# A change to a kernel

A Trainium2 kernel in raw Bass. Each change is traced through the code before it is run; then its result is given, and at the end why.

## The inputs

From the reference program:

~~~python
kernel_name = 'mk_sandwich_d1_jaxref_r8_140a74'
~~~

The reference program's inputs, by name, type and shape:

~~~text
L0_attn_x: float32 [2, 1024, 128]
L0_attn_wq: float32 [128, 1024]
L0_attn_wk_down: float32 [128, 64]
L0_attn_wv_down: float32 [128, 64]
L0_attn_wk_up: float32 [32, 128]
L0_attn_wv_up: float32 [32, 128]
L0_attn_wo: float32 [1024, 128]
L0_ffn_gate_weight: float32 [32, 128]
L0_ffn_gate_bias: float32 [32]
L0_ffn_w_gate: float32 [32, 128, 64]
L0_ffn_w_up: float32 [32, 128, 64]
L0_ffn_w_down: float32 [32, 64, 128]
L0_ffn_shared_w_gate: float32 [128, 64]
L0_ffn_shared_w_up: float32 [128, 64]
L0_ffn_shared_w_down: float32 [64, 128]
L0_ffn_anchor_w_gate: float32 [16, 128, 32]
L0_ffn_anchor_w_up: float32 [16, 128, 32]
L0_ffn_anchor_w_down: float32 [16, 32, 128]
~~~

## The kernel

This version passes the check below. Parts that the changes do not touch are left out, as marked.

~~~python
from contextlib import ExitStack
import concourse.bass as bass
from concourse import mybir
ACT = mybir.ActivationFunctionType
ALU = mybir.AluOpType
AX = mybir.AxisListType
F32 = mybir.dt.float32
F32R = mybir.dt.float32r
BF16 = mybir.dt.bfloat16
U32 = mybir.dt.uint32
P = 128
B, T, D = 2, 1024, 128
HEADS, GROUPS, HD, LAT = 8, 2, 128, 32
REP = HEADS // GROUPS
CH = 512
TPC = CH // P
CPB = T // CH
NCH = B * CPB
NT = B * T // P
SCALE = HD ** -0.5
EPS = 1e-5
QROWS = 3 * LAT
SHIFTS = 2
KROWS = QROWS + SHIFTS
MASK = -1e30
E, EI = 32, 64
L, LI = 16, 32
SI = 64
EG, ETOP, GTOP = 4, 6, 2
# ... lines 30 to 39 left out
CHUNKS = [(b, c if b == 0 else CPB - 1 - c) for b in range(B) for c in range(CPB)]
CHUNK = [CPB * b + c for b, c in CHUNKS]
# ... lines 42 to 45 left out
QRING = 3
HRING = 3
# ... lines 48 to 50 left out
ROUTED = {k: n for n, k in enumerate(k for k in range(NU) if k % MT != SHARED)}
# ... lines 52 to 55 left out
def pack(cols):
    return 4 if cols == P else 2 if cols == 2 * P else 1
# ... lines 58 to 64 stand in the diff
    return out
def p1_cols(ev):
    _, n, i, j, h, wide = ev
# ... lines 68 to 73 stand in the diff
PE_DEPTH = 17
DMA_TRIP = 200
class Order:
    def __init__(self):
        self.steps = {}
        self.bank = {}
        self.before = {}
    def step(self, engine, ev, cost, rank, *after, bank=0, until=None):
        assert ev not in self.steps, ev
        self.steps[ev] = (engine, cost, rank, [a for a in after if a], bank, until)
    def settle(self):
        steps = self.steps
        left = {ev: len(set(s[3])) for ev, s in steps.items()}
        next_of = {}
# ... lines 88 to 94 stand in the diff
        for ev in steps:
            if not left[ev]:
# ... lines 97 to 107 left out
        while any(ready.values()):
            best = None
            for engine, found in ready.items():
                options = []
                for ev in found:
                    _, _, rank, after, width, _ = steps[ev]
# ... lines 114 to 122 left out
            at, _, ev = best
            assert at < 1 << 60, ev
            engine, cost, _, _, width, _ = steps[ev]
# ... lines 126 to 141 left out
def plan():
    o = Order()
    step = o.step
    def chunk_of(n):
# ... lines 146 to 164 stand in the diff
        step("PE", ("kproj", c), 70, rank, ("xT_lo", c), ("wkv_split",), bank=1, until=("k_lo", c))
        step("ACT", ("k_hi", c), 60, rank, ("kproj", c), fed.get(c - 1) and ("k_dma", c - 1))
# ... lines 167 to 169 left out
        step("ACT", ("v_copy", c), 45, rank + 0.3, ("vproj", c))
        fed[c] = True
# ... lines 172 to 183 stand in the diff
            rank = n + 0.9 * x / len(steps) + 0.9
# ... lines 185 to 191 stand in the diff
        step("ACT", ("shift_copy", n), 60, n + 1, ("shift", n), n >= 2 and ("s_dma", n - 2))
        step("SP", ("s_dma", n), 60, n + 1, ("shift_copy", n))
        steps = p2_steps(n)
        for x, ev in enumerate(steps):
            _, _, kt, j, w = ev
# ... lines 197 to 203 stand in the diff
                on, okt = KT_AT[old]
                done = ("ones", on, okt) if okt % 2 == 0 else ("add", on, okt, 1)
# ... lines 206 to 218 left out
    for m in range(NCH):
        rank = GROUPS * m + 3.6
# ... lines 221 to 228 left out
        pace = PACE if m else 0
        step("DVE", ("post_mom2", m), 126, rank, ("post_add", m))
# ... lines 231 to 239 stand in the diff
                 r == 16 and prior and ("post_cwT", m - 1))
        step("PE", ("post_cwT", m), 45, rank + pace * ROUTE_STEPS, ("route", m, ROUTE_STEPS - 1), bank=1, until=("cwT_copy", m))
        step("ACT", ("cwT_copy", m), 45, rank + pace * ROUTE_STEPS, ("post_cwT", m), prior and ("cwb", 0, m - 1), prior and ("cwb", 1, m - 1))
        for part in range(2):
# ... lines 244 to 251 left out
    last_exp = ("exp", *p2_steps(NB - 1)[-1][1:])
    for k in range(NU):
        m, t = divmod(k, MT)
        rank = 100 + k
# ... lines 256 to 270 left out
        rank = 100 + MT * m + MT + 1
# ... lines 272 to 280 left out
KT = {at: k for k, at in enumerate(KT_AT)}
PLACED, PLAN = plan()
# ... lines 283 to 302 stand in the diff
H_LO = count("DVE", "lo")
RSTD = count("POOL", "xn_rstd", "post_rstd", "post_rstd2", "fin_rstd")
ADD = count("POOL", "add")
MUL = count("POOL", "mul")
WSPLIT = count("POOL", "wsplit")
LN = {ev: k for k, ev in enumerate(MOM)}
# ... lines 309 to 315 stand in the diff
            return ctx.enter_context(nc.sbuf_tensor(name, shape, dt))
        def sem(name):
            return ctx.enter_context(nc.semaphore(name))
        x_sb = sb("x_sb", [P, NT, D])
        xT_hi = sb("xT_hi", [P, NT * P], F32R)
        xT_lo = sb("xT_lo", [P, NT * P], F32R)
        kst = sb("kst", [P, GROUPS, B * T], F32R)
        qst = sb("qst", [P, QRING, REP, CH], F32R)
        v_sb = sb("v_sb", [P, NT, GROUPS * LAT])
        q_hi = sb("q_hi", [P, CH], F32R)
        q_lo = sb("q_lo", [P, CH], F32R)
        ylat = sb("ylat", [P, GROUPS, CH])
        w_hi = sb("w_hi", [P, 2, MT, P], F32R)
        w_lo = sb("w_lo", [P, 2, MT, P], F32R)
# ... lines 330 to 340 stand in the diff
        gwT_hi = sb("gwT_hi", [P, E], F32R)
        gwT_lo = sb("gwT_lo", [P, E], F32R)
        bias = sb("bias", [P, E])
        ident = sb("ident", [P, P])
# ... lines 345 to 349 left out
        cwb = sb("cwb", [P, 2, 2, CH])
        anchor_lo = sb("anchor_lo", [P, L])
        lower = sb("lower", [P, EG, EG])
        half = sb("half", [P, 1])
# ... lines 354 to 360 left out
        mv = sb("mv", [P, len(MOM), TPC, 2])
        var_eps = sb("var_eps", [P, len(MOM), TPC])
        neg_mean = sb("neg_mean", [P, len(MOM), TPC])
        rstd = sb("rstd", [P, len(MOM), TPC])
        offset = sb("offset", [P, len(MOM), TPC])
        normed_x = sb("normed_x", [P, TPC, D])
# ... lines 367 to 374 left out
        rank = sb("rank", [P, TPC, EG])
# ... lines 376 to 390 left out
        h_hi = sb("h_hi", [P, HRING, CH], F32R)
        h_lo = sb("h_lo", [P, HRING, CH], F32R)
        oT = sb("oT", [P, KTBUF * REP - 3 * HRING, CH])[:, 0, :]
# ... lines 394 to 399 stand in the diff
        total = ctx.enter_context(nc.psum_tensor("total", [P, CH], F32))
        def bank(ev):
            return ps[:, BANK[ev], :]
# ... lines 403 to 406 left out
        def rows_of(c):
            return x_sb[:, TPC * c:TPC * c + TPC, :]
# ... lines 409 to 416 stand in the diff
        gu_w_in = sem("gu_w_in")
        down_w_in = sem("down_w_in")
        k_in = [sem(f"k_in{c}") for c in range(NCH)]
        q_in = [sem(f"q_in{r}") for r in range(QRING)]
        shift_in = [sem(f"shift_in{r}") for r in range(QRING)]
        y_stored = sem("y_stored")
        filled = sem("filled")
# ... lines 424 to 426 left out
        mom_ready = sem("mom_ready")
# ... lines 428 to 434 stand in the diff
        copied = sem("copied")
        hi_ready = sem("hi_ready")
        lo_ready = sem("lo_ready")
# ... lines 438 to 458 left out
        x_rows = x.rearrange("b t d -> (b t) d").rearrange("(n p) d -> p n d", p=P)
# ... lines 460 to 462 left out
        def _(sp):
            def load_inner(experts, anchors, *shared):
                sp.dma_start(w_raw[:, 0:ET, :], experts.rearrange("p (t c) -> p t c", c=P)).then_inc(gu_w_in, 16)
                sp.dma_start(w_raw[:, ET:ET + LT, :], anchors.rearrange("p (t c) -> p t c", c=P)).then_inc(gu_w_in, 16)
                for r, part in enumerate(shared):
                    sp.dma_start(w_raw[:, SHARED, SI * r:SI * r + SI], part).then_inc(gu_w_in, 16)
# ... lines 469 to 476 stand in the diff
                        sp.wait_ge(misc_full, max(MISC["am",], MISC["am2",]))
                        load_inner(w_gate, anchor_w_gate, shared_w_up, shared_w_gate)
                    elif a == 1:
                        sp.wait_ge(split_done, len(WSPLITS))
# ... lines 481 to 510 left out
        def _(pool):
            links = [0]
            def link(ins):
                links[0] += 1
                ins.then_inc(pool_link, 1)
                pool.wait_ge(pool_link, links[0])
            link(nc.gpsimd.memset(ident[:], 0.0))
            nc.gpsimd.affine_select(out=ident[:], in_=ident[:], compare_op=ALU.not_equal, fill=1.0, base=0,
                                    pattern=[[-1, P]], channel_multiplier=1).then_inc(identity, 1)
# ... lines 520 to 526 stand in the diff
                    nc.gpsimd.tensor_scalar(neg_mean[:, k], mv[:, k, :, 0], -1.0, None, ALU.mult)
                    link(nc.gpsimd.tensor_scalar(var_eps[:, k], mv[:, k, :, 1], EPS, None, ALU.add))
                    link(nc.gpsimd.tensor_tensor(rstd[:, k], var_eps[:, k], half[:].to_broadcast([P, TPC]), ALU.pow))
                    nc.gpsimd.tensor_tensor(offset[:, k], neg_mean[:, k], rstd[:, k], ALU.mult).then_inc(rstd_ready, 1)
# ... lines 531 to 562 left out
                    pool.wait_ge(exp_ready, max(EXP["exp", *e[1:]] for e in p2_steps(n) if e[2] == kt and e[3] // 2 <= part))
# ... lines 564 to 572 left out
                elif kind == "wsplit":
                    _, a, t = ev
# ... lines 575 to 591 left out
                elif kind == "mul":
# ... lines 593 to 595 left out
                    if t == 0:
                        pool.wait_ge(copied, max(COPIED["cwb_copy", part, m] for part in range(2)))
                    nc.gpsimd.tensor_tensor(silu[:, k % HRING, :], silu[:, k % HRING, :], cwb[:, m % 2, t // ET, :], ALU.mult).then_inc(scaled_ready, 1)
        @block.scalar
        def _(act):
# ... lines 601 to 620 stand in the diff
                            act.wait_ge(misc_full, MISC["post_T", ev[1] - 1])
                    elif kind == "post_nrm2":
                        src = rows_of(CHUNK[ev[1]])
                    else:
                        src = tiles(bank(("fin_T", ev[1])))
# ... lines 626 to 631 left out
                    last.then_inc(normed_ready, 1)
                elif kind in ("xT_hi", "post_T_hi"):
                    c = ev[1] if kind == "xT_hi" else CHUNK[ev[1]]
# ... lines 635 to 653 stand in the diff
                    nc.scalar.activation(m_sb[:].rearrange("p g d -> p (g d)"), bank(("am2",))[:, 0:GROUPS * D], ACT.Copy).then_inc(copied, 1)
                elif kind == "v_copy":
                    c = ev[1]
                    act.wait_ge(misc_full, MISC["vproj", c])
# ... lines 658 to 665 left out
                elif kind == "exp":
                    _, n, kt, j, w = ev
                    k = KT[n, kt]
                    full = ("p2", *ev[1:])
                    cols = CH - first_col(n, kt)
# ... lines 671 to 710 left out
                elif kind == "hi":
                    k = ev[1]
                    rows = P if k in ROUTED else SI
# ... lines 714 to 724 left out
        def _(dve):
            links = [0]
            def link(ins):
                links[0] += 1
                ins.then_inc(vec_link, 1)
                dve.wait_ge(vec_link, links[0])
            def moments(ev, src):
# ... lines 732 to 737 left out
                last.then_inc(mom_ready, 1)
            def halves(dst_hi, dst_lo, src):
                link(nc.vector.tensor_copy(dst_hi, src))
# ... lines 741 to 763 stand in the diff
                    nc.vector.tensor_tensor(xT_lo[:, cols_of(c)], bank((kind[:-3], ev[1])), xT_hi[:, cols_of(c)].bitcast(F32), ALU.subtract).then_inc(lo_ready, 1)
                elif kind == "k_lo":
                    c = ev[1]
                    dve.wait_ge(hi_ready, HI["k_hi", c])
                    nc.vector.tensor_tensor(k_lo[:], bank(("kproj", c))[0:GROUPS * LAT], k_hi[:].bitcast(F32), ALU.subtract).then_inc(lo_ready, 1)
# ... lines 769 to 771 left out
                    nc.vector.tensor_tensor(q_lo[:], bank(("proj", n)), q_hi[:].bitcast(F32), ALU.subtract).then_inc(lo_ready, 1)
                elif kind == "max":
                    _, n, i, j, h, w = ev
# ... lines 775 to 805 left out
                    moments(ev, tiles(bank(("post_out", ev[1]))))
# ... lines 807 to 811 left out
                    moments(ev, tiles(bank(("fin_T", ev[1]))))
# ... lines 813 to 883 left out
                elif kind == "h":
                    k = ev[1]
                    rows = P if k in ROUTED else SI
# ... lines 887 to 893 left out
                elif kind == "lo":
                    k = ev[1]
                    rows = P if k in ROUTED else SI
# ... lines 897 to 899 left out
        def _(pe):
            def bank_turn(ev):
                for user in BEFORE[ev]:
                    kind = user[0]
                    if kind == "p1":
                        pe.wait_ge(max_ready, MAX["max", *user[1:]])
                    elif kind == "p2":
                        pe.wait_ge(exp_ready, EXP["exp", *user[1:]])
                    elif kind in ("xT", "post_T"):
                        pe.wait_ge(lo_ready, LO[kind + "_lo", user[1]])
                    elif kind == "kproj":
                        pe.wait_ge(lo_ready, LO["k_lo", user[1]])
# ... lines 912 to 918 stand in the diff
                        pe.wait_ge(copied, COPIED["v_copy", user[1]])
                    elif kind == "shift":
                        pe.wait_ge(copied, COPIED["shift_copy", user[1]])
                    elif kind == "post_logits":
                        pe.wait_ge(copied, COPIED["post_tanh", user[1]])
                    elif kind == "post_cwT":
                        pe.wait_ge(copied, COPIED["cwT_copy", user[1]])
                    elif kind == "cwb":
                        pe.wait_ge(copied, COPIED["cwb_copy", *user[1:]])
                    elif kind == "post_out":
                        pe.wait_ge(normed_ready, NORMED["post_nrm", user[1]])
                    elif kind == "fin_T":
                        pe.wait_ge(normed_ready, NORMED["fin_nrm", user[1]])
                    elif kind == "g":
                        pe.wait_ge(silu_ready, SILU["silu", user[1]])
                    else:
                        pe.wait_ge(h_lo_ready, H_LO["lo", user[1]])
            def three(dst, lhs, rhs):
                nc.tensor.matmul(dst, lhs[0], rhs[0], start=True, stop=False)
# ... lines 938 to 955 stand in the diff
                        g, j = h // REP, h % REP
                        last = nc.tensor.matmul(bank(ev)[LAT * j:LAT * j + LAT, D * g:D * g + D], smallT[:, E:E + LAT], wo_sb[:, h, :], start=True, stop=True)
                    last.then_inc(misc_full, 1)
# ... lines 959 to 964 stand in the diff
                    last.then_inc(misc_full, 1)
                elif kind == "kproj":
                    c = ev[1]
                    pe.wait_ge(wkv_ready, 1)
                    pe.wait_ge(lo_ready, LO["xT_lo", c])
                    bank_turn(ev)
                    three(bank(ev), (wkv_hi[:], wkv_lo[:]), (xT_hi[:, cols_of(c)], xT_lo[:, cols_of(c)])).then_inc(misc_full, 1)
                elif kind == "vproj":
# ... lines 973 to 977 left out
                    for t in range(TPC):
                        cols = slice(CH * c + P * t, CH * c + P * t + P)
                        last = three(bank(ev)[:, GROUPS * LAT * t:GROUPS * LAT * (t + 1)], (xT_hi[:, cols], xT_lo[:, cols]), (wkv_hi[:, wv], wkv_lo[:, wv]))
                    last.then_inc(misc_full, 1)
                elif kind == "proj":
                    n = ev[1]
# ... lines 984 to 999 stand in the diff
                    keys = p1_cols(ev)
# ... lines 1001 to 1007 left out
                elif kind == "shift":
# ... lines 1009 to 1013 left out
                    last.then_inc(misc_full, 1)
                elif kind == "p2":
                    _, n, kt, j, w = ev
                    b, c, g = BLOCKS[n]
# ... lines 1018 to 1023 stand in the diff
                    last = nc.tensor.matmul(s, kst[0:KROWS, g, at:at + P], qst[0:KROWS, n % QRING, j:j + w, CH - cols:CH], start=True, stop=not diag)
# ... lines 1025 to 1027 left out
                elif kind == "pv":
                    _, n, kt = ev
                    b, c, g = BLOCKS[n]
                    cols = slice(first_col(n, kt), CH)
                    pe.wait_ge(exp_ready, max(EXP["exp", *e[1:]] for e in p2_steps(n) if e[2] == kt))
# ... lines 1033 to 1040 left out
                elif kind == "ones":
                    _, n, kt = ev
                    cols = slice(first_col(n, kt), CH)
# ... lines 1044 to 1050 left out
                elif kind == "post_out":
# ... lines 1052 to 1057 left out
                            last = nc.tensor.matmul(bank(ev)[:, D * t:D * t + D], ylat[:, g, P * t:P * t + P], m_sb[:, g, :], start=(g == 0), stop=(g == GROUPS - 1))
                    last.then_inc(misc_full, 1)
# ... lines 1060 to 1065 stand in the diff
                        last = three(bank(ev)[:, E * t:E * t + E], (xT_hi[:, cols], xT_lo[:, cols]), (gwT_hi[:], gwT_lo[:]))
                    last.then_inc(misc_full, 1)
# ... lines 1068 to 1074 left out
                elif kind == "cwb":
                    _, part, m = ev
# ... lines 1077 to 1080 left out
                elif kind == "g":
                    k = ev[1]
                    m, t = divmod(k, MT)
                    cols = cols_of(CHUNK[m])
# ... lines 1085 to 1090 left out
                elif kind == "u":
                    k = ev[1]
                    m, t = divmod(k, MT)
                    cols = cols_of(CHUNK[m])
# ... lines 1095 to 1097 left out
                elif kind == "down":
                    k = ev[1]
                    m, t = divmod(k, MT)
                    rows = P if k in ROUTED else SI
# ... lines 1102 to 1110 left out
                elif kind == "fin_T":
                    m = ev[1]
                    pe.wait_ge(copied, COPIED["fin_copy", m])
                    bank_turn(ev)
# ... lines 1115 to 1123 stand in the diff
    from concourse.bass_utils import run_bass_kernel_spmd
    def inner(w, q):
# ... lines 1126 to 1130 left out
    laid = {
# ... lines 1132 to 1141 left out
        "ffn_w_down": lambda w: outer(w, EQ),
        "ffn_anchor_w_down": lambda w: outer(w, LQ),
# ... lines 1144 to 1152 stand in the diff
    build(nc, *args)
    r = run_bass_kernel_spmd(nc, [arrays], core_ids=[0])
    return r.results[0]["result"]
~~~

## The check

Each version is built for the chip and then run in the instruction-level simulator with its race detector on. The run must end, and the outputs must be finite and agree with the reference within bounds. A version can fail by a data race, a semaphore race, a deadlock, NaN or inf, wrong values, a read of memory that it has not written, or a refusal by the build. The simulator fills memory that was never written with NaN and refuses most reads of bytes that still belong to an earlier tile. The race detector takes semaphore waits and drains, with what follows from them, as order. Queue order serves between TensorE's matmuls and transposes, except in the row-tile case below; on another engine it does not order a compute instruction's write after an earlier compute instruction's read, whatever the distance. It also counts as data races, when nothing orders them, two engines on one PSUM bank and 32-partition quadrant, reads included; two matmuls from different row tiles of one tiling mode into one bank and quadrant; and two Pool instructions in which different Q7 cores both read or both write the same 16 partitions, the cores being counted from each operand's start partition. A wait on an engine's compute instruction covers its earlier compute instructions. Most reads of SBUF or PSUM bytes last written under another tensor's name are refused, padding included.

## Change 1, to the kernel above

~~~diff
--- before.py
+++ after.py
@@ -58,7 +58,7 @@
 def p1_steps(n):
     c = BLOCKS[n][1]
     out = []
-    for i in range(TPC):
+    for i in range(TPC) if n else reversed(range(TPC)):
         own = pack(P * (i + 1))
         out += [("p1", n, i, j, 0, 1) for j in range(REP) if c]
         out += [("p1", n, i, j, c, own) for j in range(0, REP, own)]
@@ -68,6 +68,7 @@
     return CH if h < BLOCKS[n][1] else P * (i + 1)
 def p2_steps(n):
     return [("p2", n, kt, j, w) for kt in range(kts(n)) for w in [pack(CH - first_col(n, kt))] for j in range(0, REP, w)]
+WARM = 14
 LATE = 82
 PACE = 0.5
 HOP = 10
@@ -88,7 +89,7 @@
         for ev, s in steps.items():
             for a in set(s[3]):
                 next_of.setdefault(a, []).append(ev)
-        end, lists = {}, {"PE": [], "DVE": [], "ACT": [], "POOL": [], "SP": []}
+        end, lists = {}, {"PE": [], "DVE": [], "ACT": [], "POOL": [], "SP": [], "landing": []}
         free = dict.fromkeys(lists, 0)
         ready = {e: [] for e in lists}
         users = [None] * BANKS
@@ -146,19 +147,50 @@
         b, c, _ = BLOCKS[n]
         return CPB * b + c
     step("SP", ("x_load",), 320, 0)
-    step("ACT", ("w_load",), 460, 0)
-    step("POOL", ("consts",), 220, 1.2, ("xn_rstd", 0))
-    step("DVE", ("wkv_split",), 70, 1.05, ("w_load",))
-    step("PE", ("am",), 250, 1.6, ("w_load",), bank=1, until=("a_split",))
-    step("PE", ("am2",), 150, 5, ("w_load",), bank=1, until=("m_copy",))
-    step("DVE", ("a_split",), 150, 1.5, ("am",))
-    step("ACT", ("m_copy",), 45, 5, ("am2",))
+    step("ACT", ("w_load",), 100, 0)
+    step("landing", ("small_in",), 300, 0)
+    step("landing", ("x_first",), 60, 0.1)
+    step("landing", ("wq_landed",), 200, 0.2)
+    step("landing", ("late_in",), 500, 0.3)
+    step("PE", ("warm",), 560, 0)
+    step("POOL", ("consts",), 220, 0)
+    step("DVE", ("unit_rows",), 180, 4.5, ("xT_lo", 1))
+    step("DVE", ("up_scale",), 15, 0.5, ("small_in",))
+    step("POOL", ("wk3",), 80, 0.5, ("small_in",))
+    step("DVE", ("wkv_split",), 55, 1.3, ("small_in",))
+    step("PE", ("am",), 180, 1.05, ("wq_landed",), ("up_scale",), bank=1, until=("a_lo",))
+    step("ACT", ("a3_hi",), 45, 1.05, ("am",))
+    step("DVE", ("a3_lo",), 45, 1.05, ("a3_hi",))
+    step("ACT", ("a_hi",), 38, 1.55, ("a3_lo",))
+    step("DVE", ("a_lo",), 45, 1.55, ("a_hi",))
+    step("DVE", ("gw_split",), 40, 4, ("small_in",))
+    step("PE", ("am2",), 110, 1.78, ("late_in",), bank=1, until=("m_copy",))
+    step("ACT", ("m_copy",), 45, 1.78, ("am2",))
+    step("DVE", ("xn_mom", 0), 150, 1, ("x_first",))
+    step("POOL", ("xn_rstd", 0), 110, 0, ("xn_mom", 0))
+    step("DVE", ("xn_nrm0",), 75, 1, ("xn_rstd", 0))
+    step("ACT", ("xn_nrm", 0), 75, 1, ("xn_rstd", 0))
+    step("PE", ("xT", 0), 50, 1, ("xn_nrm", 0), ("xn_nrm0",), bank=1, until=("xT_lo", 0))
+    step("ACT", ("xT_hi", 0), 60, 1, ("xT", 0))
+    step("DVE", ("xT_lo", 0), 69, 1, ("xT_hi", 0))
+    step("PE", ("vproj", 0), 140, 2.3, ("xT_lo", 0), ("wkv_split",), bank=1, until=("v_copy", 0))
+    step("ACT", ("v_copy", 0), 45, 2.3, ("vproj", 0))
+    for g in range(GROUPS):
+        rank = 1.85 if g else 0.7
+        step("PE", ("k0", g), 70, rank, ("xT_lo", 0), ("wk3",), bank=1, until=("k0_lo", g))
+        step("ACT", ("k0_hi", g), 60, rank, ("k0", g))
+        step("DVE", ("k0_lo", g), 69, rank, ("k0_hi", g))
+    for j in range(REP):
+        rank = 0.75 + 0.02 * j
+        step("PE", ("q0", j), 70, rank, ("xT_lo", 0), ("a3_lo",), bank=1, until=("q0_lo", j))
+        step("ACT", ("q0_hi", j), 60, rank, ("q0", j))
+        step("DVE", ("q0_lo", j), 69, rank, ("q0_hi", j))
     fed = {}
-    for c in range(NCH):
-        rank = 1 if c == 0 else 2.2 if c == 1 else c + 1.5
-        step("DVE", ("xn_mom", c), 126, rank, ("x_load",), fed.get(c - 1) and ("xn_nrm", c - 1))
+    for c in range(1, NCH):
+        rank = 2.2 if c == 1 else c + 1.5
+        step("DVE", ("xn_mom", c), 126, rank, ("late_in",), ("xn_nrm", c - 1), ("xT_lo", 0) if c == 1 else ("q0_lo", REP - 1))
         step("POOL", ("xn_rstd", c), 170, rank, ("xn_mom", c))
-        step("ACT", ("xn_nrm", c), 165, rank, ("xn_rstd", c), fed.get(c - 1) and ("xT", c - 1))
+        step("ACT", ("xn_nrm", c), 165, rank, ("xn_rstd", c), ("xT", c - 1), c == 1 and ("q0_hi", REP - 1))
         step("PE", ("xT", c), 110, rank, ("xn_nrm", c), bank=1, until=("xT_lo", c))
         step("ACT", ("xT_hi", c), 60, rank, ("xT", c))
         step("DVE", ("xT_lo", c), 69, rank, ("xT_hi", c))
@@ -172,12 +204,13 @@
     for n in range(NB):
         b, c, g = BLOCKS[n]
         m = chunk_of(n)
-        rank = n + 0.2 if n else 1.7
-        step("PE", ("proj", n), 70, rank, ("xT_lo", m), ("a_split",), bank=1, until=("q_lo", n))
-        step("ACT", ("q_hi", n), 60, rank, ("proj", n), n >= 1 and ("q_dma", n - 1))
-        step("DVE", ("q_lo", n), 69, rank, ("q_hi", n), n >= 1 and ("q_dma", n - 1))
-        step("SP", ("q_dma", n), 180, rank, ("q_lo", n), n >= QRING and p2_steps(n - QRING)[-1])
-        ks = [("k_dma", CPB * b + cc) for cc in range(c + 1)]
+        rank = n + 0.2 if n > 1 else 1.8
+        if n:
+            step("PE", ("proj", n), 70, rank, ("xT_lo", m), ("a_lo",), bank=1, until=("q_lo", n))
+            step("ACT", ("q_hi", n), 60, rank, ("proj", n), n >= 2 and ("q_dma", n - 1))
+            step("DVE", ("q_lo", n), 69, rank, ("q_hi", n), n >= 2 and ("q_dma", n - 1))
+            step("SP", ("q_dma", n), 180, rank, ("q_lo", n), n >= QRING and p2_steps(n - QRING)[-1])
+        ks = [("k_dma", CPB * b + cc) if CPB * b + cc else ("k0_lo", g) for cc in range(c + 1)]
         vs = [("v_copy", CPB * b + cc) for cc in range(c + 1)]
         steps = p1_steps(n)
         for x, ev in enumerate(steps):
@@ -185,7 +218,8 @@
             _, _, i, j, h, wide = ev
             cols = p1_cols(ev)
             peak = ("max", *ev[1:])
-            step("PE", ev, wide * max(19, cols * 23 // CH) + 16 * (h == c), rank, ("q_dma", n), *ks, ("consts",), bank=1, until=peak)
+            qs = [("q_dma", n)] if n else [("q0_lo", jj) for jj in range(j, j + wide)]
+            step("PE", ev, wide * max(19, cols * 23 // CH) + 16 * (h == c), rank, *qs, *ks, ("consts",), bank=1, until=peak)
             step("DVE", peak, 15 + wide * cols * 104 // 1000, rank, ev, n >= 2 and ("nm_split", n - 2))
         step("DVE", ("nm_split", n), 45, n + 1, *[("max", *ev[1:]) for ev in steps], n >= 1 and ("shift", n - 1))
         step("PE", ("shift", n), 60, n + 1, ("nm_split", n), bank=1, until=("shift_copy", n))
@@ -197,7 +231,7 @@
             rank = n + 2 + x / len(steps)
             cols = CH - first_col(n, kt)
             diag = kt >= TPC * c
-            step("PE", ev, max(19, cols * w * 23 // CH) + 16 * diag, rank, ("s_dma", n), bank=1, until=("exp", *ev[1:]))
+            step("PE", ev, max(19, cols * w * 23 // CH) + 16 * diag, rank, ("s_dma", n), b and ("unit_rows",), bank=1, until=("exp", *ev[1:]))
             old = KT[n, kt] - KTBUF
             done = None
             if old >= 0:
@@ -231,9 +265,9 @@
         step("POOL", ("post_rstd2", m), 170, rank, ("post_mom2", m))
         step("ACT", ("post_nrm2", m), 165, rank, ("post_rstd2", m))
         step("PE", ("post_T", m), 110, rank, ("post_nrm2", m), bank=1, until=("post_T_lo", m))
-        step("ACT", ("post_T_hi", m), 60, rank, ("post_T", m), ("proj", GROUPS * m + 1), ("vproj", CHUNK[m]), ("kproj", CHUNK[m]))
+        step("ACT", ("post_T_hi", m), 60, rank, ("post_T", m), ("proj", GROUPS * m + 1), ("vproj", CHUNK[m]), ("kproj", CHUNK[m]) if CHUNK[m] else ("k0", GROUPS - 1))
         step("DVE", ("post_T_lo", m), 69, rank, ("post_T_hi", m))
-        step("PE", ("post_logits", m), 130, rank, ("post_T_lo", m), ("a_split",), bank=1, until=("post_tanh", m))
+        step("PE", ("post_logits", m), 130, rank, ("post_T_lo", m), ("gw_split",), bank=1, until=("post_tanh", m))
         step("ACT", ("post_tanh", m), 28, rank, ("post_logits", m), prior and ("route", m - 1, 0))
         for r in range(ROUTE_STEPS):
             step("DVE", ("route", m, r), ROUTE_COST[r], rank + pace * r, ("route", m, r - 1) if r else ("post_tanh", m), r == 0 and ("tables",),
@@ -283,20 +317,20 @@
 BANK, BEFORE = PLACED.bank, PLACED.before
 def count(engine, *kinds):
     return {ev: k + 1 for k, ev in enumerate(e for e in PLAN[engine] if e[0] in kinds)}
-MISC = count("PE", "xT", "kproj", "vproj", "proj", "am", "am2", "shift", "post_out", "post_T", "post_logits", "post_cwT", "cwb", "fin_T")
+MISC = count("PE", "xT", "k0", "q0", "kproj", "vproj", "proj", "am", "am2", "shift", "post_out", "post_T", "post_logits", "post_cwT", "cwb", "fin_T")
 SCORES = count("PE", "p1", "p2")
 PV = count("PE", "pv")
 ONES = count("PE", "ones")
 G = count("PE", "g")
 U = count("PE", "u")
 DOWN = count("PE", "down")
-HI = count("ACT", "xT_hi", "k_hi", "q_hi", "post_T_hi")
+HI = count("ACT", "xT_hi", "a3_hi", "a_hi", "k0_hi", "q0_hi", "k_hi", "q_hi", "post_T_hi")
 NORMED = count("ACT", "xn_nrm", "post_nrm", "post_nrm2", "fin_nrm")
 COPIED = count("ACT", "m_copy", "v_copy", "shift_copy", "cwT_copy", "cwb_copy", "post_tanh", "fin_copy")
 EXP = count("ACT", "exp")
 SILU = count("ACT", "silu")
 H_HI = count("ACT", "hi")
-LO = count("DVE", "xT_lo", "k_lo", "q_lo", "post_T_lo")
+LO = count("DVE", "xT_lo", "a3_lo", "a_lo", "k0_lo", "q0_lo", "k_lo", "q_lo", "post_T_lo")
 MAX = count("DVE", "max")
 MOM = count("DVE", "xn_mom", "post_mom", "post_mom2", "fin_mom")
 H = count("DVE", "h")
@@ -309,7 +343,9 @@
 MOM_OF = {"xn_rstd": "xn_mom", "post_rstd": "post_mom", "post_rstd2": "post_mom2", "fin_rstd": "fin_mom",
           "xn_nrm": "xn_mom", "post_nrm": "post_mom", "post_nrm2": "post_mom2", "fin_nrm": "fin_mom"}
 RSTD_OF = {"xn_nrm": "xn_rstd", "post_nrm": "post_rstd", "post_nrm2": "post_rstd2", "fin_nrm": "fin_rstd"}
-def build(nc, x, wq, wk_down, wv_down, wk_up, wv_up, wo, gate_weight, gate_bias, w_gate, w_up, w_down,
+def q_landed(n):
+    return 16 * 3 * (n // QRING + (n % QRING > 0))
+def build(nc, x, wq, small, wo, gate_bias, w_gate, w_up, w_down,
           shared_w_gate, shared_w_up, shared_w_down, anchor_w_gate, anchor_w_up, anchor_w_down, out):
     with ExitStack() as ctx:
         def sb(name, shape, dt=F32):
@@ -330,11 +366,9 @@
         with nc.sbuf_tensor("k_hi", [GROUPS * LAT, CH], F32R) as k_hi, nc.sbuf_tensor("k_lo", [GROUPS * LAT, CH], F32R) as k_lo:
             pass
         wd_hi = sb("wd_hi", [P, MT, D], F32R)
-        wkv = sb("wkv", [P, P])
+        small_w = sb("small_w", [P, P + 3 * E])
         wkv_hi = sb("wkv_hi", [P, P], F32R)
         wkv_lo = sb("wkv_lo", [P, P], F32R)
-        smallT = sb("smallT", [P, 3 * E])
-        a_s = sb("a_s", [P, HEADS * LAT])
         a_hi = sb("a_hi", [P, HEADS * LAT], F32R)
         a_lo = sb("a_lo", [P, HEADS * LAT], F32R)
         m_sb = sb("m_sb", [P, GROUPS, D])
@@ -394,6 +428,9 @@
         wd_lo = sb("wd_lo", [P, MT, P], F32R)
         wqT = raw[:, 0:HEADS * HD].rearrange("p (h d) -> p h d", d=D)
         wo_sb = raw[:, HEADS * HD:2 * HEADS * HD].rearrange("p (h d) -> p h d", d=D)
+        wkv, smallT = small_w[:, 0:P], small_w[:, P:]
+        a3_hi, a3_lo = (part[:, 0, 0:REP * QROWS] for part in (h_hi, h_lo))
+        wk3_hi, wk3_lo = (part[:, 1, 0:GROUPS * QROWS] for part in (h_hi, h_lo))
         w_raw = raw[:, 0:MT * P].rearrange("p (t c) -> p t c", c=P)
         ps = ctx.enter_context(nc.psum_tensor("ps", [P, BANKS, CH], F32))
         acc = ctx.enter_context(nc.psum_tensor("acc", [P, CH], F32))
@@ -409,8 +446,7 @@
         def cols_of(c):
             return slice(CH * c, CH * c + CH)
         x_in = [sem(f"x_in{c}") for c in range(NCH)]
-        kv_w_in = sem("kv_w_in")
-        up_w_in = sem("up_w_in")
+        small_in = sem("small_in")
         wq_in = sem("wq_in")
         wo_in = sem("wo_in")
         bias_in = sem("bias_in")
@@ -428,7 +464,13 @@
         rstd_ready = sem("rstd_ready")
         normed_ready = sem("normed_ready")
         wkv_ready = sem("wkv_ready")
-        a_ready = sem("a_ready")
+        gw_ready = sem("gw_ready")
+        var0_ready = sem("var0_ready")
+        rstd0_ready = sem("rstd0_ready")
+        up_scaled = sem("up_scaled")
+        wk3_ready = sem("wk3_ready")
+        normed0_ready = sem("normed0_ready")
+        unit_rows = sem("unit_rows")
         resid_ready = sem("resid_ready")
         y_ready = sem("y_ready")
         misc_full = sem("misc_full")
@@ -469,8 +511,11 @@
             for ev in PLAN["SP"]:
                 kind = ev[0]
                 if kind == "x_load":
-                    for c in range(NCH):
+                    sp.dma_start(rows_of(0), x_rows[:, 0:TPC, :]).then_inc(x_in[0], 16)
+                    sp.dma_start(wo_sb, wo.rearrange("p (h d) -> p h d", d=D)).then_inc(wo_in, 16)
+                    for c in range(1, NCH):
                         sp.dma_start(rows_of(c), x_rows[:, TPC * c:TPC * c + TPC, :]).then_inc(x_in[c], 16)
+                    sp.dma_start(bias[:], gate_bias.partition_broadcast(P)).then_inc(bias_in, 16)
                 elif kind == "load":
                     a = ev[1]
                     if a == 0:
@@ -520,7 +565,21 @@
             pool.wait_ge(filled, 2)
             for ev in PLAN["POOL"]:
                 kind = ev[0]
-                if kind in ("xn_rstd", "post_rstd", "post_rstd2", "fin_rstd"):
+                if ev == ("xn_rstd", 0):
+                    k = LN["xn_mom", 0]
+                    pool.wait_ge(var0_ready, 1)
+                    nc.gpsimd.tensor_tensor(rstd[:, k], var_eps[:, k], half[:].to_broadcast([P, TPC]), ALU.pow).then_inc(rstd_ready, 1)
+                elif kind == "wk3":
+                    pool.wait_ge(small_in, 16)
+                    wk = wkv[:, 0:GROUPS * LAT].rearrange("p (l g) -> p g l", g=GROUPS)
+                    for g in range(GROUPS):
+                        rows = slice(QROWS * g, QROWS * g + QROWS)
+                        src = wk[:, g, :].unsqueeze(1).to_broadcast([P, 3, LAT])
+                        link(nc.gpsimd.tensor_copy(wk3_hi[:, rows].rearrange("p (r l) -> p r l", l=LAT), src))
+                        last = nc.gpsimd.tensor_tensor(wk3_lo[:, rows].rearrange("p (r l) -> p r l", l=LAT), src,
+                                                       wk3_hi[:, rows].bitcast(F32).rearrange("p (r l) -> p r l", l=LAT), ALU.subtract)
+                    last.then_inc(wk3_ready, 1)
+                elif kind in ("xn_rstd", "post_rstd", "post_rstd2", "fin_rstd"):
                     mom = (MOM_OF[kind], ev[1])
                     k = LN[mom]
                     pool.wait_ge(mom_ready, MOM[mom])
@@ -601,20 +660,37 @@
             for ev in PLAN["ACT"]:
                 kind = ev[0]
                 if kind == "w_load":
+                    act.dma_start(small_w[:], small).then_inc(small_in, 16)
                     act.dma_start(wqT, wq.rearrange("p (h d) -> p h d", d=D)).then_inc(wq_in, 16)
-                    act.dma_start(wkv[:, 0:GROUPS * LAT], wk_down).then_inc(kv_w_in, 16)
-                    act.dma_start(wkv[:, GROUPS * LAT:], wv_down).then_inc(kv_w_in, 16)
-                    for r, part in enumerate((wk_up, wv_up, gate_weight)):
-                        act.dma_start(smallT[:, E * r:E * r + E], part).then_inc(up_w_in, 16)
-                    act.dma_start(wo_sb, wo.rearrange("p (h d) -> p h d", d=D)).then_inc(wo_in, 16)
-                    act.dma_start(bias[:], gate_bias.partition_broadcast(P)).then_inc(bias_in, 16)
+                elif kind == "a3_hi":
+                    act.wait_ge(misc_full, MISC["am",])
+                    for r in range(3):
+                        last = nc.scalar.activation(a3_hi.rearrange("p (j r l) -> p r j l", l=LAT, r=3)[:, r],
+                                                    bank(("am",))[:, 0:REP * LAT].rearrange("p (l j) -> p j l", j=REP), ACT.Copy)
+                    last.then_inc(hi_ready, 1)
+                elif kind == "a_hi":
+                    act.wait_ge(lo_ready, LO["a3_lo",])
+                    nc.scalar.activation(a_hi[:], bank(("am",))[:, 0:HEADS * LAT], ACT.Copy).then_inc(hi_ready, 1)
+                elif kind == "k0_hi":
+                    g = ev[1]
+                    act.wait_ge(misc_full, MISC["k0", g])
+                    nc.scalar.activation(kst[0:QROWS, g, cols_of(0)], bank(("k0", g))[0:QROWS], ACT.Copy).then_inc(hi_ready, 1)
+                elif kind == "q0_hi":
+                    j = ev[1]
+                    act.wait_ge(misc_full, MISC["q0", j])
+                    nc.scalar.activation(qst[0:QROWS, 0, j, :], bank(("q0", j))[0:QROWS], ACT.Copy).then_inc(hi_ready, 1)
+                elif ev == ("xn_nrm", 0):
+                    k = LN["xn_mom", 0]
+                    act.wait_ge(rstd0_ready, 1)
+                    for t in range(TPC - 1, TPC):
+                        last = nc.scalar.activation(normed_x[:, t, :], x_sb[:, t, :], ACT.Identity, bias=offset[:, k, t:t + 1], scale=rstd[:, k, t:t + 1])
+                    last.then_inc(normed_ready, 1)
                 elif kind in ("xn_nrm", "post_nrm", "post_nrm2", "fin_nrm"):
                     k = LN[MOM_OF[kind], ev[1]]
                     act.wait_ge(rstd_ready, RSTD[RSTD_OF[kind], ev[1]])
                     if kind == "xn_nrm":
                         src = rows_of(ev[1])
-                        if ev[1] >= 1:
-                            act.wait_ge(misc_full, MISC["xT", ev[1] - 1])
+                        act.wait_ge(misc_full, MISC["xT", ev[1] - 1])
                     elif kind == "post_nrm":
                         src = tiles(bank(("post_out", ev[1])))
                         if ev[1] >= 1:
@@ -635,19 +711,19 @@
                     full = (kind[:-3], ev[1])
                     act.wait_ge(misc_full, MISC[full])
                     if kind == "post_T_hi":
-                        act.wait_ge(misc_full, max(MISC["proj", GROUPS * ev[1] + 1], MISC["vproj", c], MISC["kproj", c]))
+                        act.wait_ge(misc_full, max(MISC["proj", GROUPS * ev[1] + 1], MISC["vproj", c], MISC["kproj", c] if c else MISC["k0", GROUPS - 1]))
                     nc.scalar.activation(xT_hi[:, cols_of(c)], bank(full), ACT.Copy).then_inc(hi_ready, 1)
                 elif kind == "k_hi":
                     c = ev[1]
                     act.wait_ge(misc_full, MISC["kproj", c])
-                    if c >= 1:
+                    if c >= 2:
                         act.wait_ge(k_in[c - 1], 16 * 3)
                     nc.scalar.activation(k_hi[:], bank(("kproj", c))[0:GROUPS * LAT], ACT.Copy).then_inc(hi_ready, 1)
                 elif kind == "q_hi":
                     n = ev[1]
                     act.wait_ge(misc_full, MISC["proj", n])
-                    if n >= 1:
-                        act.wait_ge(q_in[(n - 1) % QRING], 16 * 3 * ((n - 1) // QRING + 1))
+                    if n >= 2:
+                        act.wait_ge(q_in[(n - 1) % QRING], q_landed(n - 1))
                     nc.scalar.activation(q_hi[:], bank(("proj", n)), ACT.Copy).then_inc(hi_ready, 1)
                 elif kind == "m_copy":
                     act.wait_ge(misc_full, MISC["am2",])
@@ -741,23 +817,53 @@
                 return nc.vector.tensor_tensor(dst_lo, src, dst_hi.bitcast(F32), ALU.subtract)
             nc.vector.memset(half[:], -0.5).then_inc(filled, 1)
             nc.vector.memset(ones[:], 1.0).then_inc(filled, 1)
-            nc.vector.memset(kst[QROWS:KROWS, :, :].bitcast(F32), 1.0).then_inc(filled, 1)
+            nc.vector.memset(kst[QROWS:KROWS, :, 0:T].bitcast(F32), 1.0).then_inc(unit_rows, 1)
             for ev in PLAN["DVE"]:
                 kind = ev[0]
                 if kind == "xn_mom":
                     c = ev[1]
                     dve.wait_ge(x_in[c], 16)
                     moments(ev, rows_of(c))
+                    if c == 0:
+                        dve.wait_ge(mom_ready, MOM[ev])
+                        nc.vector.tensor_scalar(var_eps[:, LN[ev]], mv[:, LN[ev], :, 1], EPS, None, ALU.add).then_inc(var0_ready, 1)
+                elif kind == "unit_rows":
+                    nc.vector.memset(kst[QROWS:KROWS, :, T:].bitcast(F32), 1.0).then_inc(unit_rows, 1)
                 elif kind == "wkv_split":
-                    dve.wait_ge(kv_w_in, 32)
-                    halves(wkv_hi[:], wkv_lo[:], wkv[:]).then_inc(wkv_ready, 1)
-                elif kind == "a_split":
-                    dve.wait_ge(up_w_in, 16 * 3)
-                    halves(gwT_hi[:], gwT_lo[:], smallT[:, 2 * E:3 * E])
-                    dve.wait_ge(misc_full, MISC["am",])
-                    link(nc.vector.tensor_scalar(a_s[:].rearrange("p (g l j) -> p g j l", l=LAT, j=REP),
-                                                 bank(("am",))[:, 0:HEADS * LAT].rearrange("p (g j l) -> p g j l", l=LAT, j=REP), SCALE, None, ALU.mult))
-                    halves(a_hi[:], a_lo[:], a_s[:]).then_inc(a_ready, 1)
+                    dve.wait_ge(small_in, 16)
+                    halves(wkv_hi[:], wkv_lo[:], wkv).then_inc(wkv_ready, 1)
+                elif kind == "gw_split":
+                    dve.wait_ge(small_in, 16)
+                    halves(gwT_hi[:], gwT_lo[:], smallT[:, 2 * E:3 * E]).then_inc(gw_ready, 1)
+                elif kind == "up_scale":
+                    dve.wait_ge(small_in, 16)
+                    nc.vector.tensor_scalar(smallT[:, 0:LAT], smallT[:, 0:LAT], SCALE, None, ALU.mult).then_inc(up_scaled, 1)
+                elif kind == "xn_nrm0":
+                    k = LN["xn_mom", 0]
+                    dve.wait_ge(rstd_ready, RSTD["xn_rstd", 0])
+                    nc.vector.scalar_tensor_tensor(offset[:, k], mv[:, k, :, 0], -1.0, rstd[:, k], ALU.mult, ALU.mult).then_inc(rstd0_ready, 1)
+                    dve.wait_ge(rstd0_ready, 1)
+                    for t in range(TPC - 1):
+                        last = nc.vector.tensor_scalar(normed_x[:, t, :], x_sb[:, t, :], rstd[:, k, t:t + 1], offset[:, k, t:t + 1], ALU.mult, ALU.add)
+                    last.then_inc(normed0_ready, 1)
+                elif kind == "a_lo":
+                    dve.wait_ge(hi_ready, HI["a_hi",])
+                    nc.vector.tensor_tensor(a_lo[:], bank(("am",))[:, 0:HEADS * LAT], a_hi[:].bitcast(F32), ALU.subtract).then_inc(lo_ready, 1)
+                elif kind == "a3_lo":
+                    dve.wait_ge(hi_ready, HI["a3_hi",])
+                    nc.vector.tensor_tensor(a3_lo.rearrange("p (j r l) -> p j r l", l=LAT, r=3),
+                                            bank(("am",))[:, 0:REP * LAT].rearrange("p (l j) -> p j l", j=REP).unsqueeze(2).to_broadcast([P, REP, 3, LAT]),
+                                            a3_hi.bitcast(F32).rearrange("p (j r l) -> p j r l", l=LAT, r=3), ALU.subtract).then_inc(lo_ready, 1)
+                elif kind == "k0_lo":
+                    g = ev[1]
+                    mid = kst[LAT:2 * LAT, g, cols_of(0)]
+                    dve.wait_ge(hi_ready, HI["k0_hi", g])
+                    nc.vector.tensor_tensor(mid, bank(("k0", g))[LAT:2 * LAT], mid.bitcast(F32), ALU.subtract).then_inc(lo_ready, 1)
+                elif kind == "q0_lo":
+                    j = ev[1]
+                    end = qst[2 * LAT:QROWS, 0, j, :]
+                    dve.wait_ge(hi_ready, HI["q0_hi", j])
+                    nc.vector.tensor_tensor(end, bank(("q0", j))[2 * LAT:QROWS], end.bitcast(F32), ALU.subtract).then_inc(lo_ready, 1)
                 elif kind in ("xT_lo", "post_T_lo"):
                     c = ev[1] if kind == "xT_lo" else CHUNK[ev[1]]
                     dve.wait_ge(hi_ready, HI[kind[:-2] + "hi", ev[1]])
@@ -912,7 +1018,9 @@
                     elif kind == "proj":
                         pe.wait_ge(lo_ready, LO["q_lo", user[1]])
                     elif kind == "am":
-                        pe.wait_ge(a_ready, 1)
+                        pe.wait_ge(lo_ready, LO["a_lo",])
+                    elif kind in ("k0", "q0"):
+                        pe.wait_ge(lo_ready, LO[kind + "_lo", user[1]])
                     elif kind == "am2":
                         pe.wait_ge(copied, COPIED["m_copy",])
                     elif kind == "vproj":
@@ -938,18 +1046,34 @@
                 nc.tensor.matmul(dst, lhs[0], rhs[1], start=False, stop=False)
                 return nc.tensor.matmul(dst, lhs[1], rhs[0], start=False, stop=True)
             pe.wait_ge(identity, 1)
-            pe.wait_ge(filled, 3)
+            pe.wait_ge(filled, 2)
             for ev in PLAN["PE"]:
                 kind = ev[0]
-                if kind == "am":
-                    pe.wait_ge(up_w_in, 16 * 3)
+                if kind == "warm":
+                    for _ in range(WARM):
+                        nc.tensor.matmul(total[:, 0:P], ident[:], ident[:], start=True, stop=True)
+                elif kind == "k0":
+                    g = ev[1]
+                    pe.wait_ge(wk3_ready, 1)
+                    pe.wait_ge(lo_ready, LO["xT_lo", 0])
+                    bank_turn(ev)
+                    own = slice(QROWS * g, QROWS * g + QROWS)
+                    three(bank(ev)[0:QROWS], (wk3_hi[:, own], wk3_lo[:, own]), (xT_hi[:, cols_of(0)], xT_lo[:, cols_of(0)])).then_inc(misc_full, 1)
+                elif kind == "q0":
+                    j = ev[1]
+                    pe.wait_ge(lo_ready, max(LO["a3_lo",], LO["xT_lo", 0]))
+                    bank_turn(ev)
+                    own = slice(QROWS * j, QROWS * j + QROWS)
+                    three(bank(ev)[0:QROWS], (a3_hi[:, own], a3_lo[:, own]), (xT_hi[:, cols_of(0)], xT_lo[:, cols_of(0)])).then_inc(misc_full, 1)
+                elif kind == "am":
+                    pe.wait_ge(up_scaled, 1)
                     pe.wait_ge(wq_in, 16)
                     bank_turn(ev)
                     for h in range(HEADS):
-                        last = nc.tensor.matmul(bank(ev)[:, LAT * h:LAT * h + LAT], wqT[:, h, :], smallT[:, 0:LAT], start=True, stop=True)
+                        last = nc.tensor.matmul(bank(ev)[:, 0:HEADS * LAT].rearrange("p (g l j) -> p g j l", l=LAT, j=REP)[:, h // REP, h % REP, :], wqT[:, h, :], smallT[:, 0:LAT], start=True, stop=True)
                     last.then_inc(misc_full, 1)
                 elif kind == "am2":
-                    pe.wait_ge(up_w_in, 16 * 3)
+                    pe.wait_ge(small_in, 16)
                     pe.wait_ge(wo_in, 16)
                     bank_turn(ev)
                     for h in range(HEADS):
@@ -959,6 +1083,8 @@
                 elif kind in ("xT", "post_T"):
                     nrm = ("xn_nrm" if kind == "xT" else "post_nrm2", ev[1])
                     pe.wait_ge(normed_ready, NORMED[nrm])
+                    if ev == ("xT", 0):
+                        pe.wait_ge(normed0_ready, 1)
                     bank_turn(ev)
                     for t in range(TPC):
                         last = nc.tensor.transpose(bank(ev)[:, P * t:P * t + P], normed_of(nrm)[:, t, :], ident[:])
@@ -984,16 +1110,21 @@
                     b, c, g = BLOCKS[n]
                     m = CPB * b + c
                     heads = slice(REP * LAT * g, REP * LAT * (g + 1))
-                    pe.wait_ge(a_ready, 1)
-                    pe.wait_ge(lo_ready, LO["xT_lo", m])
+                    pe.wait_ge(lo_ready, max(LO["a_lo",], LO["xT_lo", m]))
                     bank_turn(ev)
                     three(bank(ev), (a_hi[:, heads], a_lo[:, heads]), (xT_hi[:, cols_of(m)], xT_lo[:, cols_of(m)])).then_inc(misc_full, 1)
                 elif kind == "p1":
                     _, n, i, j, h, w = ev
                     b, c, g = BLOCKS[n]
-                    pe.wait_ge(q_in[n % QRING], 16 * 3 * (n // QRING + 1))
-                    for cc in range(c + 1):
-                        pe.wait_ge(k_in[CPB * b + cc], 16 * 3)
+                    if n:
+                        pe.wait_ge(q_in[n % QRING], q_landed(n))
+                    else:
+                        pe.wait_ge(lo_ready, max(LO["q0_lo", jj] for jj in range(j, j + w)))
+                    for kc in range(CPB * b, CPB * b + c + 1):
+                        if kc:
+                            pe.wait_ge(k_in[kc], 16 * 3)
+                        else:
+                            pe.wait_ge(lo_ready, LO["k0_lo", g])
                     pe.wait_ge(masks, 3)
                     bank_turn(ev)
                     at = T * b + CH * h
@@ -1018,6 +1149,7 @@
                     diag = kt >= TPC * c
                     cols = CH - first_col(n, kt)
                     pe.wait_ge(shift_in[n % QRING], 16 * (n // QRING + 1))
+                    pe.wait_ge(unit_rows, b + 1)
                     bank_turn(ev)
                     at = T * b + P * kt
                     s = bank(ev)[:, 0:w * cols].rearrange("p (w c) -> p w c", w=w)
@@ -1060,6 +1192,7 @@
                 elif kind == "post_logits":
                     m = ev[1]
                     pe.wait_ge(lo_ready, LO["post_T_lo", m])
+                    pe.wait_ge(gw_ready, 1)
                     bank_turn(ev)
                     for t in range(TPC):
                         cols = slice(CH * CHUNK[m] + P * t, CH * CHUNK[m] + P * t + P)
@@ -1115,9 +1248,10 @@
                     for t in range(TPC):
                         last = nc.tensor.transpose(bank(ev)[:, P * t:P * t + P], oT[:, P * t:P * t + P], ident[:])
                     last.then_inc(misc_full, 1)
-_NAMES = ["attn_x", "attn_wq", "attn_wk_down", "attn_wv_down", "attn_wk_up", "attn_wv_up", "attn_wo", "ffn_gate_weight", "ffn_gate_bias",
+_NAMES = ["attn_x", "attn_wq", "small", "attn_wo", "ffn_gate_bias",
           "ffn_w_gate", "ffn_w_up", "ffn_w_down", "ffn_shared_w_gate", "ffn_shared_w_up", "ffn_shared_w_down", "ffn_anchor_w_gate",
           "ffn_anchor_w_up", "ffn_anchor_w_down"]
+_SMALL = ["attn_wk_down", "attn_wv_down", "attn_wk_up", "attn_wv_up", "ffn_gate_weight"]
 def kernel(**inputs):
     import numpy as np
     import concourse.bacc as bacc
@@ -1144,9 +1278,11 @@
     }
     nc = bacc.Bacc("TRN2", target_bir_lowering=False, num_devices=1)
     arrays, args = {}, []
+    given = {name[3:]: np.asarray(a) for name, a in inputs.items()}
+    given = {name: laid[name](a) if name in laid else a for name, a in given.items()}
+    given["small"] = np.concatenate([given[name] for name in _SMALL], axis=1)
     for name in _NAMES:
-        a = np.asarray(inputs[f"L0_{name}"])
-        a = np.ascontiguousarray(laid[name](a) if name in laid else a)
+        a = np.ascontiguousarray(given[name])
         arrays[f"in_{name}"] = a
         args.append(nc.dram_tensor(f"in_{name}", a.shape, mybir.dt.from_np(a.dtype), kind="ExternalInput").ap())
     args.append(nc.dram_tensor("result", (B, T, D), F32, kind="ExternalOutput").ap())
~~~

### Trace

1. Hunks in order.
- `p1_steps`: block 0 runs `i` reversed. `WARM = 14`; a planning-only "landing" list.
- `plan`: chunk 0 gets its own steps `k0`, `q0`, `a3_*`, `wk3`, `xn_nrm0`; `kproj`, `k_dma`, `proj`, `q_dma` are dropped for index 0.
- `MISC`, `HI`, `LO` count the new kinds; `q_landed(n)` is new.
- `small_w` [128, 224] replaces `wkv`, `smallT`, `a_s`; `a3_*` and `wk3_*` are views of slots 0 and 1 of `h_hi`, `h_lo`.
- New semaphores: `small_in`, `gw_ready`, `var0_ready`, `rstd0_ready`, `up_scaled`, `wk3_ready`, `normed0_ready`, `unit_rows`.
- SP loads `wo_sb` and `bias`; Pool gains `wk3` and a short `xn_rstd 0`.
- ACT and DVE gain the hi and lo halves; the `kst` memset is split at column `T`.
- PE gains `warm` into `total`, `k0`, `q0`, a strided `am` output and new waits. The host concatenates `small`.

2. `q_landed`. Block 0 no longer increments `q_in[0]`. n=1 gives 48·(0+1)=48 and n=2 gives 48, the first use of their slots. n=3 gives 48·(1+0)=48, the first DMA group on `q_in[0]`. n=4 gives 96, n=6 gives 96, n=7 gives 144. These match three DMAs per block. The SP `q_dma` handler (lines 481 to 510) is left out; it waits on `LO["q_lo", n]` counts and, for n >= QRING, on the last `p2` of block n - QRING, as far as the printed plan suggests. `q_hi` with n=1 and `k_hi` with c=1 are now first writers, so the dropped waits guarded nothing.

3. `filled` and `unit_rows`. Two memsets now increment `filled`; PE waits for 2 and Pool for 2, so both are met by `half` and `ones`. `kst[96:98, :, 0:T]` gives `unit_rows` 1 and the step `unit_rows` gives 2. `p2` reads `kst[0:KROWS]` after `pe.wait_ge(unit_rows, b + 1)`. The second memset touches columns 1024 onward on rows 96 and 97, which batch 0 does not read. The `p1` matmul lines are left out.

4. `small_w` layout. `wkv` is columns 0:128. `smallT` is 96 columns: `wk_up` 0:32, `wv_up` 32:64, gate 64:96, with E = LAT = 32. `up_scale` writes `small_w` columns 128:160 in place; `am` reads them after `up_scaled`. Pool `wk3` reads 0:64, `am2` reads `smallT[:, 32:64]`, `gw_split` reads 64:96. All are disjoint from the scaled columns and each waits on `small_in` 16.

5. Column order of A. Previously `a_s` column was g·128 + l·4 + j, produced by the rearranged scale. Now `am` writes head h through `"p (g l j) -> p g j l"` at [h//4, h%4], column g·128 + l·4 + j, step 4. `a_hi` copies 0:256 flat, so the layout for `proj` is unchanged. All eight matmuls use `start=True, stop=True` on disjoint columns; the Trainium skill, PSUM — Partial Sum Buffer, states that such a matmul clears bits and leaves data, so earlier heads survive. SCALE moved onto `wk_up`, a change of rounding only.

6. Readers of the `am` bank. `a3_hi` (ACT) waits on `MISC["am"]`; `a3_lo` (DVE) waits on `HI["a3_hi"]`; `a_hi` waits on `LO["a3_lo"]`; `a_lo` waits on `HI["a_hi"]`. The chain never puts two engines on the bank together. `bank_turn` releases it at `LO["a_lo"]`, the last link.

7. Is the split product still complete? `a3` column j·96 + r·32 + l holds group 0, head j, three times. `q0` j writes 96 PSUM rows; `q0_hi` fills `qst[0:96, 0, j]`, `q0_lo` turns rows 64:96 into the remainder: q = (hi, hi, lo). For k, `"p (l g) -> p g l"` picks group g, replicated three times at column 96g; `k0_lo` turns rows 32:64 into the remainder: k = (hi, lo, hi). The contraction gives hi·hi + hi·lo + lo·hi. Block 1 pairs DMA-built q with `k0`-built k, and chunk 1 pairs DMA-built k likewise, so the DMA layouts must be the same; those lines are left out. The `(l g)` order parallels the `(l j)` order of `a_s`. That `BLOCKS[0]` has g=0 is also in omitted lines; `("proj", GROUPS * m + 1)` fits g = n % 2.

8. Legality of the lo steps. `k0_lo` has one PSUM input at partitions 32:64 and one SBUF input at 32:64, output there too. `q0_lo` uses 64:96. `a3_lo` has a 4-D pattern with one PSUM input. Sizes fit: 4·96 = 384 and 2·96 = 192 columns within 512.

9. Pool `wk3`. For g=0 the copy into `wk3_hi[:, 0:96]` is linked, then the subtract reads it. For g=1 the copy writes 96:192 and follows the g=0 subtract without a wait. Do they conflict? The columns differ, every operand starts at partition 0, so each Q7 core keeps its own 16 partitions. `wk3_ready` rides on the last subtract and covers the earlier one. Pool also writes F32R in `wsplit`, whose lines are left out.

10. Chunk 0 normalisation. `var_eps` is written after `dve.wait_ge(mom_ready, MOM[ev])`. Pool waits on `var0_ready` and increments `rstd_ready` once, so `RSTD` counts hold. DVE writes `offset` after `RSTD["xn_rstd", 0]`, waits on `rstd0_ready`, writes `normed_x` tiles 0 to 2. ACT writes tile 3 after `rstd0_ready`, which follows the Pool write of `rstd`. `xT 0` waits on both `normed_ready` and `normed0_ready`. `xn_nrm 1` overwrites `normed_x` after `MISC["xT", 0]`, which follows both writers.

11. Later overwrites. Under their own names, `h_hi`/`h_lo` slots 0 and 1 are rewritten by `hi` and `lo`, which depend on PE `u` results; these come after `k0` and `q0` in the PE queue, and a wait on a later PE instruction covers earlier ones. The views share the tensor name. `xT_hi` of chunk 0 is rewritten by `post_T_hi` after `MISC["proj", 1]` and `MISC["k0", 1]`; `q0` feeds block 0's scores, which precede `post_T 0` on PE. `qst` slot 0 is rewritten by `q_dma 3` behind the last `p2` of block 0. `w_raw` overwrites `raw` after `max(MISC["am"], MISC["am2"])`, and `am2` waits on `wo_in`.

12. `warm`. It reads `ident` after `identity` 1 and writes `total[:, 0:128]`; the later `ones` matmuls are ordered by the PE queue, with the same full row tile. Their start flags are left out.

13. `p1` waits. n=0 waits on `q0_lo` for heads j..j+w−1 and `k0_lo 0`; n=1 waits on `q_in[1]` 48 and `k0_lo 1`; n=2 adds `k_in[1]` 48. Each lo follows its hi. Every new wait has a matching plan edge, directly or through `xT_lo 0`, so no cycle appears in the printed lines. `bank_turn` covers `k0` and `q0`. Space shrinks by `a_s`.

14. No fault is established. The riskiest new access is the in-place rewrite of `qst[64:96, 0, j]` and `kst[32:64, g]`, closed by `dve.wait_ge(hi_ready, HI["q0_hi", j])` and PE's waits on `LO`. Residual risk lies in omitted handlers and the DMA row layout. The forecast is a pass.

Verdict before the run: it passes the check (chance of passing: 66 in 100).

### Result

The version passed the check.

## Why change 1 passed

A near version failed with a data race:

~~~text
PsumBankConflict: PSUM bank conflict (core 0): DVE READ(ps) and the earlier Activation READ(ps) both use PSUM bank 0, partitions 0-31, and nothing orders them: the earlier instruction is Activation instruction #7 and engine DVE is only synchronized with Activation instructions through #6.
Prior Instruction I-711 : ACT Activation wait:S[misc_full]>=1 out=[dt.float32r@a_hi_set:[[256, 128], [1, 256]]] in=[dt.float32@ps_set:[[3072, 128], [1, 256]], 0, 1, 0] func=ActivationFunctionType.Copy  update:S[hi_ready]++1
[cut]
~~~

From that version to this one:

~~~diff
--- before.py
+++ after.py
@@ -162,6 +162,6 @@
     step("ACT", ("a3_hi",), 45, 1.05, ("am",))
     step("DVE", ("a3_lo",), 45, 1.05, ("a3_hi",))
-    step("ACT", ("a_hi",), 38, 1.55, ("am",))
-    step("DVE", ("a_lo",), 45, 1.55, ("a_hi",), ("a3_lo",))
+    step("ACT", ("a_hi",), 38, 1.55, ("a3_lo",))
+    step("DVE", ("a_lo",), 45, 1.55, ("a_hi",))
     step("DVE", ("gw_split",), 40, 4, ("small_in",))
     step("PE", ("am2",), 110, 1.78, ("late_in",), bank=1, until=("m_copy",))
@@ -670,5 +670,5 @@
                     last.then_inc(hi_ready, 1)
                 elif kind == "a_hi":
-                    act.wait_ge(misc_full, MISC["am",])
+                    act.wait_ge(lo_ready, LO["a3_lo",])
                     nc.scalar.activation(a_hi[:], bank(("am",))[:, 0:HEADS * LAT], ACT.Copy).then_inc(hi_ready, 1)
                 elif kind == "k0_hi":
~~~

The `am` bank now has four readers on two engines: `a3_hi` and `a_hi` on ACT, `a3_lo` and `a_lo` on DVE. The deciding rule comes from the check and from the Trainium skill, PSUM — Partial Sum Buffer: two engines may not use one bank and 32-partition quadrant without an order between them, and a read against a read collides too.

In the near version `a_hi` waited only on `MISC["am",]`, which is the `wait:S[misc_full]>=1` of I-711. DVE was synchronized with ACT through #6 and `a_hi` was #7. The other party is cut from the message. Of the two DVE readers of that bank the printed waits leave `a3_lo`, which waits only on `HI["a3_hi",]` and reads columns 0:128 of that bank while `a_hi` reads 0:256. `a_lo` waits on `HI["a_hi",]` and so covers #7.

The line `act.wait_ge(lo_ready, LO["a3_lo",])` closes the gap. The readers then form one chain: `am`, `a3_hi`, `a3_lo`, `a_hi`, `a_lo`. That wait also implies `am` is complete, since `a3_hi` waited on `misc_full`. The plan edge `("a_hi",)` after `("a3_lo",)` matches the wait. Before the change the printed code shows a single reader of this bank, DVE in `a_split`, so no pair could collide. `k0` and `q0` hold by the same hi-then-lo waits on `hi_ready`. A chip run of either version: not run.

The trace in hindsight. Step 6 decided it: it traced the four readers of the `am` bank and found the wait on `LO["a3_lo",]`. One sentence of step 13 is false: not every new wait has a matching plan edge. `act.wait_ge(rstd0_ready, 1)` in `("xn_nrm", 0)` waits on DVE's `xn_nrm0`, while the plan gives that step only the edge `("xn_rstd", 0)`. The pass shows that no deadlock came of it. Step 14 ranked the in-place rewrites of `qst` and `kst` as riskiest; the near version shows the `am` bank was the place that broke. Steps 2, 3, 7, 9, 11, 12 and 13 rested partly on left-out lines. The pass settles those doubts for the simulator: the `q_dma` handler, the row layout of the DMA-built q and k, g=0 for block 0, Pool writing F32R, and the start flags after `warm`.

To carry over. When a change splits the evacuation of one PSUM bank among ACT and DVE steps, list every reader of that bank and check that each waits on the previous reader from the other engine, not only on the matmul that filled it.
